# Finer gather groups for the last batch tile, a reordered mid-kernel schedule, and finer hand-offs between layers in the last tile

A Trainium2 kernel in raw Bass, reviewed for correctness before it was run.

## The reference

~~~python
import numpy as np
import jax
import jax.numpy as jnp
def _softmax(x, axis=-1):
    return jax.nn.softmax(x, axis=axis)
def _gelu(x):
    return jax.nn.gelu(x, approximate=True)
def _silu(x):
    return jax.nn.silu(x)
def _sigmoid(x):
    return jax.nn.sigmoid(x)
def _layernorm(x, axis=-1, eps=1e-05):
    m = jnp.mean(x, axis=axis, keepdims=True)
    v = jnp.var(x, axis=axis, keepdims=True)
    return (x - m) / jnp.sqrt(v + eps)
def _scatter_add(tgt, idx, src, axis=0):
    return tgt.at[idx].add(src)
def _segment_sum(src, seg, n):
    return jax.ops.segment_sum(src, seg, n)
kernel_name = 'mk_dlrm_tower_d1_rec_r8_26dd7d'
def setup_inputs(seed: int=0):
    np.random.seed(seed)
    _w = jnp.asarray
    def _rec_inputs():
        import jax
        import jax.numpy as jnp
        _tk = jax.random.key(seed)
        ids = jnp.stack([jax.random.randint(jax.random.fold_in(_tk, 200 + f), (512,), 0, v, jnp.int32) for f, v in enumerate([1250, 1250, 12500, 1000, 1000, 1250, 125000, 1250, 1000, 1250, 1000, 1000, 1250, 12500, 1000, 1250, 12500, 1000, 12500, 1000, 1000, 12500, 12500, 12500, 1000, 1000])], axis=1)
        tbl_0 = 0.05 * jax.random.normal(jax.random.fold_in(_tk, 500 + 0), (1250, 128), jnp.float32)
        tbl_1 = 0.05 * jax.random.normal(jax.random.fold_in(_tk, 500 + 1), (1250, 128), jnp.float32)
        tbl_2 = 0.05 * jax.random.normal(jax.random.fold_in(_tk, 500 + 2), (12500, 128), jnp.float32)
        tbl_3 = 0.05 * jax.random.normal(jax.random.fold_in(_tk, 500 + 3), (1000, 128), jnp.float32)
        tbl_4 = 0.05 * jax.random.normal(jax.random.fold_in(_tk, 500 + 4), (1000, 128), jnp.float32)
        tbl_5 = 0.05 * jax.random.normal(jax.random.fold_in(_tk, 500 + 5), (1250, 128), jnp.float32)
        tbl_6 = 0.05 * jax.random.normal(jax.random.fold_in(_tk, 500 + 6), (125000, 128), jnp.float32)
        tbl_7 = 0.05 * jax.random.normal(jax.random.fold_in(_tk, 500 + 7), (1250, 128), jnp.float32)
        tbl_8 = 0.05 * jax.random.normal(jax.random.fold_in(_tk, 500 + 8), (1000, 128), jnp.float32)
        tbl_9 = 0.05 * jax.random.normal(jax.random.fold_in(_tk, 500 + 9), (1250, 128), jnp.float32)
        tbl_10 = 0.05 * jax.random.normal(jax.random.fold_in(_tk, 500 + 10), (1000, 128), jnp.float32)
        tbl_11 = 0.05 * jax.random.normal(jax.random.fold_in(_tk, 500 + 11), (1000, 128), jnp.float32)
        tbl_12 = 0.05 * jax.random.normal(jax.random.fold_in(_tk, 500 + 12), (1250, 128), jnp.float32)
        tbl_13 = 0.05 * jax.random.normal(jax.random.fold_in(_tk, 500 + 13), (12500, 128), jnp.float32)
        tbl_14 = 0.05 * jax.random.normal(jax.random.fold_in(_tk, 500 + 14), (1000, 128), jnp.float32)
        tbl_15 = 0.05 * jax.random.normal(jax.random.fold_in(_tk, 500 + 15), (1250, 128), jnp.float32)
        tbl_16 = 0.05 * jax.random.normal(jax.random.fold_in(_tk, 500 + 16), (12500, 128), jnp.float32)
        tbl_17 = 0.05 * jax.random.normal(jax.random.fold_in(_tk, 500 + 17), (1000, 128), jnp.float32)
        tbl_18 = 0.05 * jax.random.normal(jax.random.fold_in(_tk, 500 + 18), (12500, 128), jnp.float32)
        tbl_19 = 0.05 * jax.random.normal(jax.random.fold_in(_tk, 500 + 19), (1000, 128), jnp.float32)
        tbl_20 = 0.05 * jax.random.normal(jax.random.fold_in(_tk, 500 + 20), (1000, 128), jnp.float32)
        tbl_21 = 0.05 * jax.random.normal(jax.random.fold_in(_tk, 500 + 21), (12500, 128), jnp.float32)
        tbl_22 = 0.05 * jax.random.normal(jax.random.fold_in(_tk, 500 + 22), (12500, 128), jnp.float32)
        tbl_23 = 0.05 * jax.random.normal(jax.random.fold_in(_tk, 500 + 23), (12500, 128), jnp.float32)
        tbl_24 = 0.05 * jax.random.normal(jax.random.fold_in(_tk, 500 + 24), (1000, 128), jnp.float32)
        tbl_25 = 0.05 * jax.random.normal(jax.random.fold_in(_tk, 500 + 25), (1000, 128), jnp.float32)
        _rk = jax.random.fold_in(_tk, 7)
        r_dense_features = -0.000520686 + 1.00062 * jax.random.normal(jax.random.fold_in(_rk, 101), (512, 128), jnp.float32)
        W_top1 = 0.0405887 * jax.random.normal(jax.random.fold_in(_tk, 801), (607, 512), jnp.float32)
        W_top2 = 0.0441942 * jax.random.normal(jax.random.fold_in(_tk, 802), (512, 256), jnp.float32)
        W_top3 = 0.0625 * jax.random.normal(jax.random.fold_in(_tk, 803), (256, 1), jnp.float32)
        b_top1 = jnp.zeros((512,), jnp.float32)
        b_top2 = jnp.zeros((256,), jnp.float32)
        return (r_dense_features, ids, tbl_0, tbl_1, tbl_2, tbl_3, tbl_4, tbl_5, tbl_6, tbl_7, tbl_8, tbl_9, tbl_10, tbl_11, tbl_12, tbl_13, tbl_14, tbl_15, tbl_16, tbl_17, tbl_18, tbl_19, tbl_20, tbl_21, tbl_22, tbl_23, tbl_24, tbl_25, W_top1, b_top1, W_top2, b_top2, W_top3)
    r_dense_features, ids, tbl_0, tbl_1, tbl_2, tbl_3, tbl_4, tbl_5, tbl_6, tbl_7, tbl_8, tbl_9, tbl_10, tbl_11, tbl_12, tbl_13, tbl_14, tbl_15, tbl_16, tbl_17, tbl_18, tbl_19, tbl_20, tbl_21, tbl_22, tbl_23, tbl_24, tbl_25, W_top1, b_top1, W_top2, b_top2, W_top3 = _rec_inputs()
    def _L0_rec_setup():
        import jax, jax.numpy as jnp
        import numpy as np
        F = 26
        N = F + 1
        _TRIU_I, _TRIU_J = np.triu_indices(N, k=1)
        key = jax.random.key(seed)
        k1, k2 = jax.random.split(key)
        B, D = (2048, 128)
        dense_features = jax.random.normal(k1, (B, D), dtype=jnp.float32)
        sparse_features = jax.random.normal(k2, (B, F, D), dtype=jnp.float32)
        return {'dense_features': dense_features, 'sparse_features': sparse_features}
    _L0_rec_all = _L0_rec_setup()
    _L0_rec_in = {k: v for k, v in _L0_rec_all.items() if k in ()}
    del _L0_rec_all
    return {'r_dense_features': r_dense_features, 'ids': ids, 'tbl_0': tbl_0, 'tbl_1': tbl_1, 'tbl_2': tbl_2, 'tbl_3': tbl_3, 'tbl_4': tbl_4, 'tbl_5': tbl_5, 'tbl_6': tbl_6, 'tbl_7': tbl_7, 'tbl_8': tbl_8, 'tbl_9': tbl_9, 'tbl_10': tbl_10, 'tbl_11': tbl_11, 'tbl_12': tbl_12, 'tbl_13': tbl_13, 'tbl_14': tbl_14, 'tbl_15': tbl_15, 'tbl_16': tbl_16, 'tbl_17': tbl_17, 'tbl_18': tbl_18, 'tbl_19': tbl_19, 'tbl_20': tbl_20, 'tbl_21': tbl_21, 'tbl_22': tbl_22, 'tbl_23': tbl_23, 'tbl_24': tbl_24, 'tbl_25': tbl_25, 'W_top1': W_top1, 'b_top1': b_top1, 'W_top2': W_top2, 'b_top2': b_top2, 'W_top3': W_top3}
def reference(r_dense_features, ids, tbl_0, tbl_1, tbl_2, tbl_3, tbl_4, tbl_5, tbl_6, tbl_7, tbl_8, tbl_9, tbl_10, tbl_11, tbl_12, tbl_13, tbl_14, tbl_15, tbl_16, tbl_17, tbl_18, tbl_19, tbl_20, tbl_21, tbl_22, tbl_23, tbl_24, tbl_25, W_top1, b_top1, W_top2, b_top2, W_top3):
    import jax
    import jax.numpy as jnp
    def _L0_rec_ref(dense_features, sparse_features):
        import jax, jax.numpy as jnp
        import numpy as np
        F = 26
        N = F + 1
        _TRIU_I, _TRIU_J = np.triu_indices(N, k=1)
        combined = jnp.concatenate([dense_features[:, None, :], sparse_features], axis=1)
        interactions = jnp.einsum('bnd,bmd->bnm', combined, combined)
        interactions_flat = interactions[:, _TRIU_I, _TRIU_J]
        return jnp.concatenate([dense_features, interactions_flat], axis=1)
    e = jnp.stack([tbl_0[ids[:, 0]], tbl_1[ids[:, 1]], tbl_2[ids[:, 2]], tbl_3[ids[:, 3]], tbl_4[ids[:, 4]], tbl_5[ids[:, 5]], tbl_6[ids[:, 6]], tbl_7[ids[:, 7]], tbl_8[ids[:, 8]], tbl_9[ids[:, 9]], tbl_10[ids[:, 10]], tbl_11[ids[:, 11]], tbl_12[ids[:, 12]], tbl_13[ids[:, 13]], tbl_14[ids[:, 14]], tbl_15[ids[:, 15]], tbl_16[ids[:, 16]], tbl_17[ids[:, 17]], tbl_18[ids[:, 18]], tbl_19[ids[:, 19]], tbl_20[ids[:, 20]], tbl_21[ids[:, 21]], tbl_22[ids[:, 22]], tbl_23[ids[:, 23]], tbl_24[ids[:, 24]], tbl_25[ids[:, 25]]], axis=1)
    z = _L0_rec_ref(r_dense_features, e)
    z = z.reshape(z.shape[0], -1)
    h = jnp.concatenate([z, r_dense_features], axis=1)
    h = jnp.maximum(h @ W_top1 + b_top1, 0.0)
    h = jnp.maximum(h @ W_top2 + b_top2, 0.0)
    y = h @ W_top3
    return y
_drawn_inputs = setup_inputs
def setup_inputs(seed=0):
    import zlib
    import numpy as np
    out = dict(_drawn_inputs(seed))
    spreads = {'b_top1': (0.0, 0.1), 'b_top2': (0.0, 0.1)}
    factors = {}
    for name, (base, spread) in spreads.items():
        noise = np.random.default_rng([zlib.crc32(name.encode()), seed]).standard_normal(out[name].shape)
        drawn = base * np.exp(spread * noise) if base else spread * noise
        out[name] = jnp.asarray(drawn.astype(out[name].dtype))
    for name, factor in factors.items():
        out[name] = (out[name] * factor).astype(out[name].dtype)
    return out
~~~

## The kernel before

This version passed the check below.

~~~python
from contextlib import ExitStack
import numpy as np
import concourse.bass as bass
from concourse import mybir
ALU = mybir.AluOpType
ACT = mybir.ActivationFunctionType
F32 = mybir.dt.float32
F32R = mybir.dt.float32r
BF16 = mybir.dt.bfloat16
I32 = mybir.dt.int32
I16 = mybir.dt.int16
P = 128
B = 512
D = 128
F = 26
N = F + 1
NPAD = 32
RUN = 2
TILES = B // P
BANK = 512
H1, H2 = 512, 256
M1, M2 = H1 // P, H2 // P
ONEHOT_TABLES = [4, 10, 11, 17, 19, 20, 24, 25, 3, 8, 14]
VP = 125
CHUNKS = [8] * 11
CH = max(CHUNKS)
SIZES = sorted(set(CHUNKS))
FIRST_COLUMN = {c: sum(x + 1 for x in SIZES if x < c) for c in SIZES}
ROW_COLUMNS = sum(c + 1 for c in SIZES)
UNITS = [[0], [1, 2], [3, 4], [5, 6], [7, 8], [9, 10]]
UNIT_OF = [u for u, members in enumerate(UNITS) for _ in members]
COMPARED = [CHUNKS[members[0]] - 1 for members in UNITS]
BEFORE_UNIT = [sum(COMPARED[:u]) for u in range(len(UNITS))]
UNIT_RING = 2
IDROW_RING = 3
SLOTS = max(CHUNKS[members[0]] * len(members) for members in UNITS)
assert sum(UNITS, []) == list(range(len(CHUNKS))) and all(len({CHUNKS[h] for h in m}) == 1 for m in UNITS)
LOW_BEFORE = []
_owed = []
for _u, _members in enumerate(UNITS):
    _end = COMPARED[_u]
    _places = {_c: [(h, half) for h in _owed] for half, _c in enumerate((3, 4))}
    for _c, half in ((4 if _u == 1 else _end, 0), (_end, 1)):
        _places[_c] = _places.get(_c, []) + [(_members[0], half)]
    LOW_BEFORE.append(_places)
    _owed = _members[1:]
LOW_AT_END = [(h, half) for h in _owed for half in range(2)]
VP_A = VP // 16 * 16
NOH = len(ONEHOT_TABLES)
TABLE_RING = 4
WORK_RING = 2
ROWS_RING = 2
HALF = B // 2
LOOKUPS = [(h, 0, B) for h in range(NOH - 2)]
LOOKUPS += [(h, a, a + HALF) for a in (0, HALF) for h in (NOH - 2, NOH - 1)]
FIRST_HALF_UP_TO = NOH
GATHERED = [f for f in range(F) if f not in ONEHOT_TABLES]
ORDER = [0] + [f + 1 for f in ONEHOT_TABLES] + [f + 1 for f in GATHERED]
FIRST_GATHERED = 1 + NOH
GROUP_SIZES = [4, 4, 4, 3]
GROUP_STARTS = [sum(GROUP_SIZES[:i]) for i in range(len(GROUP_SIZES))]
GROUPS = [(t, i, k) for t in range(TILES) for i, k in zip(GROUP_STARTS, GROUP_SIZES)]
assert sum(GROUP_SIZES) == len(GATHERED)
AFTER_LOOKUP = [[], [], [], [0], [1], [2], [3], [4], [5], [6], [7]]
LOOKED_UP_BESIDE = sum(len(gs) for gs in AFTER_LOOKUP)
assert sum(AFTER_LOOKUP, []) == list(range(LOOKED_UP_BESIDE)) and len(AFTER_LOOKUP) == FIRST_HALF_UP_TO
GROUPS_UP_TO = [sum(t <= tile for t, _, _ in GROUPS) for tile in range(TILES)]
WARM_UP = 13
GATHERS_PER_LOOKUP = 3
GATHERS_AHEAD = 6
HIGH, LOW = PARTS = range(2)
def rounded(h, half):
    return h + 1 + (half if h == 0 else 1)
TRI = 3
TRIANGLE = []
_at = 0
for _i in range(0, N, TRI):
    TRIANGLE.append((_i, N - 1 - _i, _at))
    _at += TRI * (N - 1 - _i)
ZC = -(-_at // P)
ZUSED = _at
CHUNK_ENDS = [min(r for r, (_, n, at) in enumerate(TRIANGLE) if at + TRI * n >= min((c + 1) * P, ZUSED)) for c in range(ZC)]
QUARTERS = 4
SPQ = NPAD // QUARTERS
def packed_w1(w1):
    first_row = [D + sum(N - 1 - a for a in range(i)) for i in range(N)]
    packed = np.zeros((ZC * P, H1), w1.dtype)
    for i, length, at in TRIANGLE:
        for u in range(TRI):
            for k, other in enumerate(ORDER[i + u + 1:]):
                low, high = sorted((ORDER[i + u], other))
                packed[at + u * length + k] = w1[first_row[low] + high - low - 1]
    chunks = list(packed.reshape(ZC, P, H1)) + [w1[0:D], w1[w1.shape[0] - D:]]
    return np.ascontiguousarray(np.stack(chunks, axis=1))
def build(nc, dense_by_column, ids, ids_by_table, tables, w1, w2, columns, identity, out):
    with ExitStack() as ctx:
        def sb(name, shape, dt):
            return ctx.enter_context(nc.sbuf_tensor(name, shape, dt))
        def sem(name):
            return ctx.enter_context(nc.semaphore(name))
        ident_sb = sb("ident_sb", [P, P], F32)
        row_id = sb("row_id", [P, ROW_COLUMNS], F32)
        distance = sb("distance", [VP, 2, B], F32)
        first_abs = sb("first_abs", [P, 1], F32)
        ident = ident_sb[:, :]
        zeros = sb("zeros", [P, BANK], BF16)
        ids_sb = sb("ids_sb", [P, TILES, F], I32)
        dense_sb = sb("dense_sb", [D, B], F32)
        rows_sb = sb("rows_sb", [P, ROWS_RING, len(GATHERED), D], F32)
        xt = sb("xt", [P, B // RUN, N, RUN], F32)
        table_sb = sb("table_sb", [P, TABLE_RING, CH * D], F32)
        parts_sb = [sb(f"part{i}_sb", [VP, WORK_RING, CH * D], F32R) for i in PARTS]
        idrow = sb("idrow", [P, IDROW_RING, 2, B], I16)
        onehot = sb("onehot", [VP, UNIT_RING, SLOTS, B], F32R)
        zz = table_sb[:, 0, 0:(N + 1) * NPAD].rearrange("p (m n) -> p m n", n=NPAD)
        z = sb("z", [P, ZC * P], F32)
        zt = table_sb[:, 1, 0:2 * ZC * P].rearrange("p (t c b) -> p t c b", t=2, c=ZC)
        h1 = table_sb[:, 2, 0:2 * H1].rearrange("p (t m b) -> p t m b", t=2, m=M1)
        h2 = table_sb[:, 3, 0:TILES * H2].rearrange("p (t m b) -> p t m b", t=TILES, m=M2)
        w1_sb = sb("w1_sb", [P, ZC + 2, H1], F32)
        w1d = sb("w1d", [P, H1], F32)
        w2_sb = sb("w2_sb", [P, M1, H2], F32)
        columns_sb = sb("columns_sb", [P, M1 + 2 * M2], F32)
        b1_sb = columns_sb[:, 0:M1]
        b2_sb = columns_sb[:, M1:M1 + M2]
        w3_sb = columns_sb[:, M1 + M2:M1 + 2 * M2]
        y_sb = sb("y_sb", [P, P], F32)
        def bank(name, banks=1):
            return ctx.enter_context(nc.psum_tensor(name, [P, banks, BANK], F32))
        ps_a = bank("ps_a", 2)
        ps_rows = bank("ps_rows", 2)
        ps_gram = bank("ps_gram", 2)
        ps_z = bank("ps_z")
        ps_h2 = bank("ps_h2")
        SPB = NPAD // 2
        ids_landed = sem("ids_landed")
        ident_landed = sem("ident_landed")
        row_id_ready = sem("row_id_ready")
        dense_landed = sem("dense_landed")
        w1_landed = sem("w1_landed")
        layers_landed = sem("layers_landed")
        idrow_landed = [sem(f"idrow_landed{i}") for i in range(IDROW_RING)]
        table_landed = [sem(f"table_landed{i}") for i in range(TABLE_RING)]
        group_landed = [sem(f"group_landed{g}") for g in range(len(GROUPS))]
        zeros_ready = sem("zeros_ready")
        gram_zeroed = sem("gram_zeroed")
        w1d_summed = sem("w1d_summed")
        onehot_ready = sem("onehot_ready")
        last_onehot_ready = sem("last_onehot_ready")
        dense_copied = sem("dense_copied")
        distance_ready = sem("distance_ready")
        part_ready = [sem(f"part{i}_ready") for i in PARTS]
        lookup_done = sem("lookup_done")
        lookup_copied = sem("lookup_copied")
        group_turned = sem("group_turned")
        group_copied = sem("group_copied")
        gram_done = sem("gram_done")
        blocks_turned = sem("blocks_turned")
        triangle_packed = sem("triangle_packed")
        z_turned = sem("z_turned")
        z_copied = sem("z_copied")
        last_packed = sem("last_packed")
        last_turned = sem("last_turned")
        last_copied = sem("last_copied")
        h1_done = sem("h1_done")
        h1_low_ready = sem("h1_low_ready")
        h1_high_ready = sem("h1_high_ready")
        h2_done = sem("h2_done")
        h2_ready = sem("h2_ready")
        y_done = sem("y_done")
        y_copied = sem("y_copied")
        stored = sem("stored")
        def unit_onehot(u, c):
            members = UNITS[u]
            chunks = CHUNKS[members[0]]
            slots = onehot[:, u % UNIT_RING, 0:len(members) * chunks, :]
            return slots.rearrange("p (i c) b -> p i c b", c=chunks)[:, :, c, :]
        def diagonal(i, length):
            flat, step = zz[:, :, :].rearrange("p m n -> p (m n)"), NPAD + 1
            first = i * step + 1
            return flat[:, first:first + TRI * step].rearrange("p (r l) -> p r l", r=TRI)[:, :, 0:length]
        def h1_block(t, m):
            return ps_a[:, m // 2, (m % 2) * P:(m % 2 + 1) * P]
        def h2_block(t, m):
            if t == TILES - 1:
                return ps_rows[:, m, 0:P]
            return ps_h2[:, 0, m * P:(m + 1) * P]
        def last_z(c):
            return ps_gram[:, c - 1, 0:P] if c else ps_z[:, 0, 0:P]
        def y_row(t):
            return ps_h2[NPAD * t:NPAD * t + 1, 0, H2:H2 + P]
        def load_ids(queue, u):
            first, n = UNITS[u][0], len(UNITS[u])
            queue.dma_start(idrow[:, u % IDROW_RING, 0:n, :], ids_by_table[:, first:first + n, :]) \
                 .then_inc(idrow_landed[u % IDROW_RING], 16)
        def load_first_table(queue, a, b):
            n = CHUNKS[0] * D
            rows = tables[ONEHOT_TABLES[0]].rearrange("(p c) d -> p (c d)", c=CHUNKS[0])
            queue.dma_start(table_sb[a:b, 0, 0:n], rows[a:b, :]).then_inc(table_landed[0], 16)
        block = ctx.enter_context(nc.Block())
        @block.sync
        def _(sp):
            def load_table(h):
                s, f = h % TABLE_RING, ONEHOT_TABLES[h]
                u = UNIT_OF[h]
                if h == UNITS[u][0]:
                    if u >= IDROW_RING:
                        sp.wait_ge(onehot_ready, BEFORE_UNIT[u - IDROW_RING] + COMPARED[u - IDROW_RING])
                        sp.wait_ge(distance_ready, u - IDROW_RING + 1)
                    load_ids(sp, u)
                if h >= TABLE_RING:
                    sp.wait_ge(part_ready[LOW], 2 * (h - TABLE_RING + 1))
                n = CHUNKS[h] * D
                rows = tables[f].rearrange("(p c) d -> p (c d)", c=CHUNKS[h])
                sp.dma_start(table_sb[0:VP_A, s, 0:n], rows[0:VP_A, :]).then_inc(table_landed[s], 16)
                sp.dma_start(table_sb[VP_A:VP, s, 0:n], rows[VP_A:VP, :]).then_inc(table_landed[s], 16)
            sp.dma_start(ids_sb[:, :, :], ids).then_inc(ids_landed, 16)
            load_first_table(sp, 0, VP_A)
            sp.wait_ge(idrow_landed[0], 16)
            for h in range(1, TABLE_RING):
                load_table(h)
            sp.dma_start(dense_sb[:, :], dense_by_column).then_inc(dense_landed, 16)
            sp.dma_start(ident_sb[:, :], identity).then_inc(ident_landed, 16)
            for h in range(TABLE_RING, NOH):
                load_table(h)
            sp.dma_start(w1_sb[:, :, :], w1).then_inc(w1_landed, 16)
            sp.dma_start(w2_sb[:, :, :], w2).then_inc(layers_landed, 16)
            sp.dma_start(columns_sb[:, :], columns).then_inc(layers_landed, 16)
            sp.wait_ge(y_copied, TILES)
            sp.dma_start(out.rearrange("(t p) o -> t (o p)", p=P), y_sb[0:P:NPAD, :]).then_inc(stored, 16)
            sp.wait_ge(stored, 16)
        @block.gpsimd
        def _(pool):
            for c in SIZES:
                first = FIRST_COLUMN[c]
                pool.iota(row_id[:, first:first + c], [[1, c]], base=0, channel_multiplier=c,
                          allow_small_or_imprecise_dtypes=True).then_inc(row_id_ready, 1)
                pool.iota(row_id[:, first + c:first + c + 1], [[1, 1]], base=1 - c, channel_multiplier=-c,
                          allow_small_or_imprecise_dtypes=True).then_inc(row_id_ready, 1)
            pool.wait_ge(ids_landed, 16)
            for g, (t, first, n) in enumerate(GROUPS):
                if t >= ROWS_RING:
                    pool.wait_ge(group_turned, g - ROWS_RING * len(GROUP_SIZES) + 1)
                for k in range(first, first + n):
                    f = GATHERED[k]
                    issued = t * len(GATHERED) + k
                    if issued >= GATHERS_AHEAD and (issued - GATHERS_AHEAD) % GATHERS_PER_LOOKUP == 0:
                        lookups = (issued - GATHERS_AHEAD) // GATHERS_PER_LOOKUP + 1
                        pool.wait_ge(lookup_done, min(lookups, len(LOOKUPS)))
                    pool.indirect_dma_start(
                        rows_sb[:, t % ROWS_RING, k, :], None, tables[f],
                        bass.IndirectOffsetOnAxis(ids_sb[:, t, f:f + 1], 0),
                    ).then_inc(group_landed[g], 16)
        @block.tensor
        def _(pe):
            def lookup(i, quarters=range(4)):
                h, a, b = LOOKUPS[i]
                w, chunks, u = h % WORK_RING, CHUNKS[h], UNIT_OF[h]
                member = h - UNITS[u][0]
                if i >= 2 and 0 in quarters:
                    pe.wait_ge(lookup_copied, i - 1)
                for half in range(2):
                    for part in PARTS:
                        if 2 * half + part not in quarters:
                            continue
                        if part == HIGH:
                            pe.wait_ge(part_ready[HIGH], rounded(h, half))
                        else:
                            pe.wait_ge(part_ready[LOW], 2 * h + 1 + half)
                        for c in range(half * chunks // 2, (half + 1) * chunks // 2):
                            if part == HIGH and c < chunks - 1:
                                pe.wait_ge(onehot_ready, BEFORE_UNIT[u] + c + 1)
                            elif part == HIGH:
                                pe.wait_ge(last_onehot_ready, u + 1)
                            last = pe.matmul(ps_a[:, i % 2, a:b], parts_sb[part][:, w, c * D:(c + 1) * D],
                                             unit_onehot(u, c)[:, member, a:b], start=(part == HIGH and c == 0),
                                             stop=(part == LOW and c == chunks - 1))
                if 3 in quarters:
                    last.then_inc(lookup_done, 1)
            def turn_group(g):
                t, first, n = GROUPS[g]
                if g >= 2:
                    pe.wait_ge(group_copied, g - 1)
                if g == 0:
                    pe.wait_ge(ident_landed, 16)
                pe.wait_ge(group_landed[g], 16 * n)
                for slot in range(n):
                    last = pe.transpose(ps_rows[:, g % 2, slot * P:(slot + 1) * P],
                                        rows_sb[:, t % ROWS_RING, first + slot, :], ident)
                last.then_inc(group_turned, 1)
            def gram(t, quarter):
                half, first = divmod(quarter * SPQ, SPB)
                if quarter == 0:
                    pe.wait_ge(group_copied, GROUPS_UP_TO[t])
                    pe.wait_ge(lookup_copied, FIRST_HALF_UP_TO if t < TILES // 2 else len(LOOKUPS))
                    if t == 0:
                        pe.wait_ge(dense_copied, 1)
                        pe.wait_ge(gram_zeroed, 1)
                    else:
                        pe.wait_ge(blocks_turned, t)
                for s in range(first, first + SPQ):
                    for j in range(P // NPAD):
                        b = t * P + j * NPAD + half * SPB + s
                        x = xt[:, b // RUN, :, b % RUN]
                        last = pe.matmul(ps_gram[j * NPAD:j * NPAD + N, half, s * N:(s + 1) * N], x, x,
                                         start=True, stop=True)
                if quarter == QUARTERS - 1:
                    last.then_inc(gram_done, 1)
            def turn_z(t):
                pe.wait_ge(triangle_packed, t + 1)
                if t:
                    pe.wait_ge(z_copied, t)
                for c in range(ZC):
                    last = pe.transpose(ps_z[:, 0, c * P:(c + 1) * P], z[:, c * P:(c + 1) * P], ident)
                last.then_inc(z_turned, 1)
            def turn_last_z(c):
                pe.wait_ge(last_packed, c + 1)
                if c == 0:
                    pe.wait_ge(z_copied, TILES - 1)
                pe.transpose(last_z(c), z[:, c * P:(c + 1) * P], ident).then_inc(last_turned, 1)
            def layer1_last_pairs(c):
                t = TILES - 1
                pe.wait_ge(last_copied, c + 1)
                for m in range(M1):
                    last = pe.matmul(h1_block(t, m), w1_sb[:, c, m * P:(m + 1) * P],
                                     zt[:, t % 2, c, :], start=False, stop=(c == ZC - 1), skip_group_check=True)
                    if c == ZC - 1 and m % 2:
                        last.then_inc(h1_done, 1)
            def layer1_dense(t, k):
                if k == 0 and t == 0:
                    pe.wait_ge(w1d_summed, 1)
                    pe.wait_ge(lookup_copied, len(LOOKUPS))
                if t:
                    pe.wait_ge(h1_high_ready if k else h1_low_ready, t)
                for m in range(2 * k, 2 * k + 2):
                    pe.matmul(h1_block(t, m), w1d[:, m * P:(m + 1) * P],
                              dense_sb[:, t * P:(t + 1) * P], start=(m % 2 == 0), stop=False, skip_group_check=True)
            def layer1_pairs(t, m):
                if m == 0:
                    if t == 0:
                        pe.wait_ge(w1_landed, 16)
                    pe.wait_ge(z_copied, t + 1)
                for c in range(ZC):
                    last = pe.matmul(h1_block(t, m), w1_sb[:, c, m * P:(m + 1) * P],
                                     zt[:, t % 2, c, :], start=False, stop=(c == ZC - 1), skip_group_check=True)
                if m % 2:
                    last.then_inc(h1_done, 1)
            def layer2(t, half):
                if half == 0:
                    pe.wait_ge(layers_landed, 32)
                    if t:
                        pe.wait_ge(h2_ready, M2 * t)
                pe.wait_ge(h1_high_ready if half else h1_low_ready, t + 1)
                for k in range(half * M1 // 2, (half + 1) * M1 // 2):
                    for m in range(M2):
                        last = pe.matmul(h2_block(t, m), w2_sb[:, k, m * P:(m + 1) * P], h1[:, t % 2, k, :],
                                         start=(k == 0 and m == 0), stop=(k == M1 - 1), skip_group_check=True)
                if half:
                    last.then_inc(h2_done, 1)
            def layer2_last():
                t = TILES - 1
                for half, ready in enumerate((h1_low_ready, h1_high_ready)):
                    pe.wait_ge(ready, t + 1)
                    for m in range(M2):
                        for k in range(half * M1 // 2, (half + 1) * M1 // 2):
                            last = pe.matmul(h2_block(t, m), w2_sb[:, k, m * P:(m + 1) * P], h1[:, t % 2, k, :],
                                             start=(k == 0), stop=(k == M1 - 1))
                        if half:
                            last.then_inc(h2_done, 1)
            def layer3(tiles):
                for k in range(M2):
                    if tiles[-1] == TILES - 1:
                        pe.wait_ge(h2_ready, M2 * (TILES - 1) + k + 1)
                    elif k == 0:
                        pe.wait_ge(h2_ready, M2 * (tiles[-1] + 1))
                    for t in tiles:
                        last = pe.matmul(y_row(t), w3_sb[:, k:k + 1], h2[:, t, k, :],
                                         start=(k == 0), stop=(k == M2 - 1))
                last.then_inc(y_done, 1)
            pe.wait_ge(zeros_ready, 1)
            for _ in range(WARM_UP):
                pe.matmul(ps_z[:, 0, :], zeros[:, 0:P], zeros[:, :], start=True, stop=True)
            for i in range(FIRST_HALF_UP_TO):
                lookup(i)
                for g in AFTER_LOOKUP[i]:
                    turn_group(g)
            lookup(FIRST_HALF_UP_TO, [0, 1])
            gram(0, 0)
            lookup(FIRST_HALF_UP_TO, [2, 3])
            gram(0, 1)
            lookup(FIRST_HALF_UP_TO + 1, [0, 1])
            gram(0, 2)
            gram(0, 3)
            lookup(FIRST_HALF_UP_TO + 1, [2, 3])
            turn_group(8)
            layer1_dense(0, 0)
            layer1_dense(0, 1)
            turn_z(0)
            turn_group(9)
            gram(1, 0)
            layer1_pairs(0, 0)
            layer1_pairs(0, 1)
            gram(1, 1)
            layer1_pairs(0, 2)
            layer1_pairs(0, 3)
            gram(1, 2)
            layer2(0, 0)
            gram(1, 3)
            layer2(0, 1)
            layer1_dense(1, 0)
            layer1_dense(1, 1)
            turn_group(10)
            turn_z(1)
            turn_group(11)
            gram(2, 0)
            layer1_pairs(1, 0)
            layer1_pairs(1, 1)
            gram(2, 1)
            layer1_pairs(1, 2)
            layer1_pairs(1, 3)
            gram(2, 2)
            layer2(1, 0)
            gram(2, 3)
            layer2(1, 1)
            layer1_dense(2, 0)
            layer1_dense(2, 1)
            turn_group(12)
            turn_z(2)
            turn_group(13)
            layer1_pairs(2, 0)
            layer1_pairs(2, 1)
            turn_group(14)
            layer1_pairs(2, 2)
            turn_group(15)
            layer1_pairs(2, 3)
            gram(3, 0)
            gram(3, 1)
            layer2(2, 0)
            layer1_dense(3, 0)
            gram(3, 2)
            gram(3, 3)
            layer2(2, 1)
            layer1_dense(3, 1)
            for c in range(ZC):
                turn_last_z(c)
            for c in range(ZC):
                layer1_last_pairs(c)
            layer3(range(TILES - 1))
            layer2_last()
            layer3([TILES - 1])
        @block.vector
        def _(dve):
            dve.memset(zeros[:, :], 0.0).then_inc(zeros_ready, 1)
            dve.memset(ps_gram[:, :, 0:SPB * N], 0.0).then_inc(gram_zeroed, 1)
            dve.wait_ge(row_id_ready, 2 * len(SIZES))
            def compare(u):
                members, w = UNITS[u], u % IDROW_RING
                n = len(members)
                dve.wait_ge(idrow_landed[w], 16 * (u // IDROW_RING + 1))
                if u >= UNIT_RING:
                    dve.wait_ge(lookup_done, UNITS[u - UNIT_RING][-1] + 1)
                first = FIRST_COLUMN[CHUNKS[members[0]]]
                for c in range(COMPARED[u]):
                    for h, half in LOW_BEFORE[u].get(c, []):
                        make_low(h, half)
                    dve.tensor_scalar(unit_onehot(u, c), idrow[0:VP, w, 0:n, :],
                                      row_id[0:VP, first + c:first + c + 1], None, ALU.is_equal).then_inc(onehot_ready, 1)
                for h, half in LOW_BEFORE[u].get(COMPARED[u], []):
                    make_low(h, half)
            def make_low(h, half):
                s, w, middle = h % TABLE_RING, h % WORK_RING, CHUNKS[h] // 2 * D
                columns = slice(middle, CHUNKS[h] * D) if half else slice(0, middle)
                dve.wait_ge(part_ready[HIGH], rounded(h, half))
                dve.tensor_tensor(parts_sb[LOW][:, w, columns], table_sb[0:VP, s, columns],
                                  parts_sb[HIGH][:, w, columns].bitcast(F32), ALU.subtract).then_inc(part_ready[LOW], 1)
            for u in range(len(UNITS)):
                compare(u)
            for h, half in LOW_AT_END:
                make_low(h, half)
            dve.wait_ge(part_ready[LOW], 2 * NOH)
            dve.memset(z[:, ZUSED:], 0.0)
            dve.wait_ge(w1_landed, 16)
            dve.tensor_tensor(w1d[:, :], w1_sb[:, ZC, :], w1_sb[:, ZC + 1, :], ALU.add).then_inc(w1d_summed, 1)
            def pack(t):
                dve.wait_ge(gram_done, t + 1)
                if t:
                    dve.wait_ge(triangle_packed, t)
                blocks = ps_gram[:, :, 0:SPB * N].rearrange("p k (s m) -> p m k s", m=N)
                dve.transpose(zz[:, 0:N, :], blocks).then_inc(blocks_turned, 1)
                dve.wait_ge(blocks_turned, t + 1)
                if t:
                    dve.wait_ge(z_turned, t)
                for r, (i, length, at) in enumerate(TRIANGLE):
                    last = dve.tensor_copy(
                        z[:, at:at + TRI * length].rearrange("p (r l) -> p r l", r=TRI),
                        diagonal(i, length))
                    if t == TILES - 1 and r in CHUNK_ENDS:
                        last.then_inc(last_packed, 1)
                if t < TILES - 1:
                    last.then_inc(triangle_packed, 1)
            def relu1_high(t):
                dve.wait_ge(h1_done, 2 * (t + 1))
                if t == 0:
                    dve.wait_ge(layers_landed, 32)
                if t >= 2:
                    dve.wait_ge(h2_done, t - 1)
                for m in range(M1 // 2, M1):
                    last = dve.tensor_scalar(h1[:, t % 2, m, :], h1_block(t, m),
                                             b1_sb[:, m:m + 1], 0.0, ALU.add, ALU.max)
                last.then_inc(h1_high_ready, 1)
            pack(0)
            relu1_high(0)
            pack(1)
            relu1_high(1)
            pack(2)
            relu1_high(2)
            pack(3)
            relu1_high(3)
        @block.scalar
        def _(act):
            def round_table(h):
                s, w = h % TABLE_RING, h % WORK_RING
                act.wait_ge(table_landed[s], 32 * (h // TABLE_RING + 1))
                if h >= WORK_RING:
                    act.wait_ge(lookup_done, h - WORK_RING + 1)
                n = CHUNKS[h] * D
                for first, end in ((0, n // 2), (n // 2, n)) if h == 0 else ((0, n),):
                    act.copy(parts_sb[HIGH][:, w, first:end], table_sb[0:VP, s, first:end]).then_inc(part_ready[HIGH], 1)
            def last_onehot(u):
                members, w = UNITS[u], u % IDROW_RING
                n, chunks = len(members), CHUNKS[members[0]]
                negated = FIRST_COLUMN[chunks] + chunks
                act.wait_ge(idrow_landed[w], 16 * (u // IDROW_RING + 1))
                if u:
                    act.wait_ge(last_onehot_ready, u)
                act.activation(distance[:, 0:n, :], idrow[0:VP, w, 0:n, :], ACT.Abs, bias=row_id[0:VP, negated:negated + 1]) \
                   .then_inc(distance_ready, 1)
                if u >= UNIT_RING:
                    act.wait_ge(lookup_done, UNITS[u - UNIT_RING][-1] + 1)
                act.wait_ge(distance_ready, u + 1)
                act.activation(unit_onehot(u, chunks - 1), distance[:, 0:n, :], ACT.Relu, bias=1.0, scale=-1.0) \
                   .then_inc(last_onehot_ready, 1)
            def copy_lookup(i):
                h, a, b = LOOKUPS[i]
                act.wait_ge(lookup_done, i + 1)
                act.copy(xt[:, a // RUN:b // RUN, 1 + h, :],
                         ps_a[:, i % 2, a:b].rearrange("p (q r) -> p q r", r=RUN)).then_inc(lookup_copied, 1)
            def copy_group(g):
                t, first, n = GROUPS[g]
                slots = slice(FIRST_GATHERED + first, FIRST_GATHERED + first + n)
                act.wait_ge(group_turned, g + 1)
                act.copy(xt[:, t * P // RUN:(t + 1) * P // RUN, slots, :].rearrange("p q n r -> p n q r"),
                         ps_rows[:, g % 2, 0:n * P].rearrange("p (n q r) -> p n q r", n=n, r=RUN)).then_inc(group_copied, 1)
            def copy_z(t):
                act.wait_ge(z_turned, t + 1)
                if t >= 2:
                    act.wait_ge(h1_done, 2 * (t - 1))
                act.copy(zt[:, t % 2, :, :], ps_z[:, 0, 0:ZC * P].rearrange("p (c b) -> p c b", c=ZC)).then_inc(z_copied, 1)
            def copy_last_z(c):
                act.wait_ge(last_turned, c + 1)
                if c == 0:
                    act.wait_ge(h1_done, 2 * (TILES - 2))
                act.copy(zt[:, (TILES - 1) % 2, c, :], last_z(c)).then_inc(last_copied, 1)
            def relu1_low(t):
                act.wait_ge(h1_done, 2 * t + 1)
                if t == 0:
                    act.wait_ge(layers_landed, 32)
                if t >= 2:
                    act.wait_ge(h2_done, t - 1)
                for m in range(M1 // 2):
                    last = act.activation(h1[:, t % 2, m, :], h1_block(t, m), ACT.Relu, bias=b1_sb[:, m:m + 1])
                last.then_inc(h1_low_ready, 1)
            def relu2(t):
                for m in range(M2):
                    act.wait_ge(h2_done, t + 1 + (m if t == TILES - 1 else 0))
                    act.activation(h2[:, t, m, :], h2_block(t, m), ACT.Relu, bias=b2_sb[:, m:m + 1]) \
                       .then_inc(h2_ready, 1)
            def copy_y(t):
                act.wait_ge(y_done, 2 if t == TILES - 1 else 1)
                act.copy(y_sb[NPAD * t:NPAD * t + 1, :], y_row(t)).then_inc(y_copied, 1)
            load_ids(act, 0)
            load_first_table(act, VP_A, VP)
            act.wait_ge(zeros_ready, 1)
            act.activation(first_abs[:, :], zeros[:, 0:1], ACT.Abs)
            act.wait_ge(row_id_ready, 2 * len(SIZES))
            last_onehot(0)
            for h in range(WORK_RING):
                round_table(h)
            last_onehot(1)
            for h in range(FIRST_HALF_UP_TO):
                copy_lookup(h)
                if h + WORK_RING < NOH:
                    round_table(h + WORK_RING)
                u = UNIT_OF[h]
                if h == UNITS[u][-1] and u + UNIT_RING < len(UNITS):
                    last_onehot(u + UNIT_RING)
                if h == WORK_RING:
                    act.wait_ge(dense_landed, 16)
                    act.copy(xt[:, :, 0, :], dense_sb[:, :].rearrange("p (q r) -> p q r", r=RUN)).then_inc(dense_copied, 1)
                for g in AFTER_LOOKUP[h]:
                    copy_group(g)
            copy_lookup(FIRST_HALF_UP_TO)
            copy_lookup(FIRST_HALF_UP_TO + 1)
            copy_group(8)
            copy_z(0)
            copy_group(9)
            relu1_low(0)
            relu2(0)
            copy_group(10)
            copy_z(1)
            copy_group(11)
            relu1_low(1)
            relu2(1)
            copy_group(12)
            copy_z(2)
            copy_group(13)
            relu1_low(2)
            copy_group(14)
            copy_group(15)
            relu2(2)
            for c in range(ZC):
                copy_last_z(c)
            relu1_low(3)
            for done in range(TILES - 1):
                copy_y(done)
            relu2(TILES - 1)
            copy_y(TILES - 1)
_INPUTS = [f"tbl_{f}" for f in range(F)]
def kernel(**inputs):
    import concourse.bacc as bacc
    from concourse.bass_utils import run_bass_kernel_spmd
    nc = bacc.Bacc("TRN2", target_bir_lowering=False, num_devices=1)
    arrays = {name: np.ascontiguousarray(inputs[name]) for name in _INPUTS}
    arrays["dense_by_column"] = np.ascontiguousarray(np.asarray(inputs["r_dense_features"]).T)
    ids = np.asarray(inputs["ids"])
    by_table = ids.T[ONEHOT_TABLES].astype(np.int16)
    arrays["ids_by_table"] = np.ascontiguousarray(np.broadcast_to(by_table[None, :, :], (P, NOH, B)))
    arrays["ids"] = np.ascontiguousarray(ids.reshape(TILES, P, F).transpose(1, 0, 2))
    arrays["w1"] = packed_w1(np.asarray(inputs["W_top1"]))
    arrays["w2"] = np.ascontiguousarray(np.asarray(inputs["W_top2"]).reshape(M1, P, H2).transpose(1, 0, 2))
    b1, b2, w3 = (np.asarray(inputs[name]) for name in ("b_top1", "b_top2", "W_top3"))
    arrays["columns"] = np.ascontiguousarray(
        np.concatenate([b1.reshape(M1, P).T, b2.reshape(M2, P).T, w3.reshape(M2, P).T], axis=1))
    arrays["identity"] = np.eye(P, dtype=np.float32)
    a = {name: nc.dram_tensor(name, x.shape, mybir.dt.from_np(x.dtype), kind="ExternalInput").ap()
         for name, x in arrays.items()}
    out = nc.dram_tensor("y", (B, 1), F32, kind="ExternalOutput").ap()
    build(nc, a["dense_by_column"], a["ids"], a["ids_by_table"], [a[f"tbl_{f}"] for f in range(F)],
          a["w1"], a["w2"], a["columns"], a["identity"], out)
    result = run_bass_kernel_spmd(nc, [arrays], core_ids=[0])
    return result.results[0]["y"]
~~~

## The change

The version shortens the tail of the last batch tile. Its final gather group is split in two so the last transposes start earlier, and group transposes, Gram quarters and copies are moved to fill waits on TensorE and ScalarE. In the last tile, layer 1 signals each 128-row block as it finishes, the ReLUs follow block by block, and layer 2 starts as soon as the first block is ready. Layer 3 of the first three tiles moves ahead of the last tile's `layer1_last_pairs`.

~~~diff
--- before.py
+++ after.py
@@ -57,11 +57,14 @@
 GATHERED = [f for f in range(F) if f not in ONEHOT_TABLES]
 ORDER = [0] + [f + 1 for f in ONEHOT_TABLES] + [f + 1 for f in GATHERED]
 FIRST_GATHERED = 1 + NOH
 GROUP_SIZES = [4, 4, 4, 3]
-GROUP_STARTS = [sum(GROUP_SIZES[:i]) for i in range(len(GROUP_SIZES))]
-GROUPS = [(t, i, k) for t in range(TILES) for i, k in zip(GROUP_STARTS, GROUP_SIZES)]
-assert sum(GROUP_SIZES) == len(GATHERED)
+LAST_GROUP_SIZES = [4, 4, 4, 2, 1]
+SIZES_OF_TILE = [GROUP_SIZES] * (TILES - 1) + [LAST_GROUP_SIZES]
+GROUPS = [(t, sum(sizes[:i]), k) for t, sizes in enumerate(SIZES_OF_TILE) for i, k in enumerate(sizes)]
+assert all(sum(sizes) == len(GATHERED) for sizes in SIZES_OF_TILE)
+FREED_BY = {g: max(e for e, (s, j, m) in enumerate(GROUPS) if s == t - ROWS_RING and j < i + k)
+            for g, (t, i, k) in enumerate(GROUPS) if t >= ROWS_RING}
 AFTER_LOOKUP = [[], [], [], [0], [1], [2], [3], [4], [5], [6], [7]]
 LOOKED_UP_BESIDE = sum(len(gs) for gs in AFTER_LOOKUP)
 assert sum(AFTER_LOOKUP, []) == list(range(LOOKED_UP_BESIDE)) and len(AFTER_LOOKUP) == FIRST_HALF_UP_TO
 GROUPS_UP_TO = [sum(t <= tile for t, _, _ in GROUPS) for tile in range(TILES)]
@@ -239,9 +242,9 @@
                           allow_small_or_imprecise_dtypes=True).then_inc(row_id_ready, 1)
             pool.wait_ge(ids_landed, 16)
             for g, (t, first, n) in enumerate(GROUPS):
                 if t >= ROWS_RING:
-                    pool.wait_ge(group_turned, g - ROWS_RING * len(GROUP_SIZES) + 1)
+                    pool.wait_ge(group_turned, FREED_BY[g] + 1)
                 for k in range(first, first + n):
                     f = GATHERED[k]
                     issued = t * len(GATHERED) + k
                     if issued >= GATHERS_AHEAD and (issued - GATHERS_AHEAD) % GATHERS_PER_LOOKUP == 0:
@@ -323,9 +326,9 @@
                 pe.wait_ge(last_copied, c + 1)
                 for m in range(M1):
                     last = pe.matmul(h1_block(t, m), w1_sb[:, c, m * P:(m + 1) * P],
                                      zt[:, t % 2, c, :], start=False, stop=(c == ZC - 1), skip_group_check=True)
-                    if c == ZC - 1 and m % 2:
+                    if c == ZC - 1:
                         last.then_inc(h1_done, 1)
             def layer1_dense(t, k):
                 if k == 0 and t == 0:
                     pe.wait_ge(w1d_summed, 1)
@@ -358,16 +361,19 @@
                 if half:
                     last.then_inc(h2_done, 1)
             def layer2_last():
                 t = TILES - 1
-                for half, ready in enumerate((h1_low_ready, h1_high_ready)):
-                    pe.wait_ge(ready, t + 1)
+                for k in range(M1 // 2):
+                    pe.wait_ge(h1_low_ready, t + k + 1)
                     for m in range(M2):
-                        for k in range(half * M1 // 2, (half + 1) * M1 // 2):
-                            last = pe.matmul(h2_block(t, m), w2_sb[:, k, m * P:(m + 1) * P], h1[:, t % 2, k, :],
-                                             start=(k == 0), stop=(k == M1 - 1))
-                        if half:
-                            last.then_inc(h2_done, 1)
+                        pe.matmul(h2_block(t, m), w2_sb[:, k, m * P:(m + 1) * P], h1[:, t % 2, k, :],
+                                  start=(k == 0), stop=False)
+                pe.wait_ge(h1_high_ready, t + 1)
+                for m in range(M2):
+                    for k in range(M1 // 2, M1):
+                        last = pe.matmul(h2_block(t, m), w2_sb[:, k, m * P:(m + 1) * P], h1[:, t % 2, k, :],
+                                         start=False, stop=(k == M1 - 1))
+                    last.then_inc(h2_done, 1)
             def layer3(tiles):
                 for k in range(M2):
                     if tiles[-1] == TILES - 1:
                         pe.wait_ge(h2_ready, M2 * (TILES - 1) + k + 1)
@@ -389,51 +395,52 @@
             lookup(FIRST_HALF_UP_TO, [2, 3])
             gram(0, 1)
             lookup(FIRST_HALF_UP_TO + 1, [0, 1])
             gram(0, 2)
+            lookup(FIRST_HALF_UP_TO + 1, [2, 3])
             gram(0, 3)
-            lookup(FIRST_HALF_UP_TO + 1, [2, 3])
             turn_group(8)
             layer1_dense(0, 0)
             layer1_dense(0, 1)
+            gram(1, 0)
             turn_z(0)
             turn_group(9)
-            gram(1, 0)
             layer1_pairs(0, 0)
             layer1_pairs(0, 1)
             gram(1, 1)
             layer1_pairs(0, 2)
             layer1_pairs(0, 3)
             gram(1, 2)
+            turn_group(10)
             layer2(0, 0)
             gram(1, 3)
             layer2(0, 1)
+            turn_group(11)
             layer1_dense(1, 0)
             layer1_dense(1, 1)
-            turn_group(10)
             turn_z(1)
-            turn_group(11)
             gram(2, 0)
             layer1_pairs(1, 0)
             layer1_pairs(1, 1)
             gram(2, 1)
+            turn_group(12)
             layer1_pairs(1, 2)
             layer1_pairs(1, 3)
             gram(2, 2)
             layer2(1, 0)
             gram(2, 3)
             layer2(1, 1)
+            turn_group(13)
             layer1_dense(2, 0)
             layer1_dense(2, 1)
-            turn_group(12)
             turn_z(2)
-            turn_group(13)
+            turn_group(14)
             layer1_pairs(2, 0)
             layer1_pairs(2, 1)
-            turn_group(14)
             layer1_pairs(2, 2)
             turn_group(15)
             layer1_pairs(2, 3)
+            turn_group(16)
             gram(3, 0)
             gram(3, 1)
             layer2(2, 0)
             layer1_dense(3, 0)
@@ -442,11 +449,11 @@
             layer2(2, 1)
             layer1_dense(3, 1)
             for c in range(ZC):
                 turn_last_z(c)
+            layer3(range(TILES - 1))
             for c in range(ZC):
                 layer1_last_pairs(c)
-            layer3(range(TILES - 1))
             layer2_last()
             layer3([TILES - 1])
         @block.vector
         def _(dve):
@@ -497,8 +504,16 @@
                     if t == TILES - 1 and r in CHUNK_ENDS:
                         last.then_inc(last_packed, 1)
                 if t < TILES - 1:
                     last.then_inc(triangle_packed, 1)
+            def relu1_last_high():
+                t = TILES - 1
+                dve.wait_ge(h2_done, t - 1)
+                for m in range(M1 // 2, M1):
+                    dve.wait_ge(h1_done, 2 * t + m + 1)
+                    last = dve.tensor_scalar(h1[:, t % 2, m, :], h1_block(t, m),
+                                             b1_sb[:, m:m + 1], 0.0, ALU.add, ALU.max)
+                last.then_inc(h1_high_ready, 1)
             def relu1_high(t):
                 dve.wait_ge(h1_done, 2 * (t + 1))
                 if t == 0:
                     dve.wait_ge(layers_landed, 32)
@@ -514,9 +529,9 @@
             relu1_high(1)
             pack(2)
             relu1_high(2)
             pack(3)
-            relu1_high(3)
+            relu1_last_high()
         @block.scalar
         def _(act):
             def round_table(h):
                 s, w = h % TABLE_RING, h % WORK_RING
@@ -569,8 +584,15 @@
                     act.wait_ge(h2_done, t - 1)
                 for m in range(M1 // 2):
                     last = act.activation(h1[:, t % 2, m, :], h1_block(t, m), ACT.Relu, bias=b1_sb[:, m:m + 1])
                 last.then_inc(h1_low_ready, 1)
+            def relu1_last_low():
+                t = TILES - 1
+                act.wait_ge(h2_done, t - 1)
+                for m in range(M1 // 2):
+                    act.wait_ge(h1_done, 2 * t + m + 1)
+                    act.activation(h1[:, t % 2, m, :], h1_block(t, m), ACT.Relu, bias=b1_sb[:, m:m + 1]) \
+                       .then_inc(h1_low_ready, 1)
             def relu2(t):
                 for m in range(M2):
                     act.wait_ge(h2_done, t + 1 + (m if t == TILES - 1 else 0))
                     act.activation(h2[:, t, m, :], h2_block(t, m), ACT.Relu, bias=b2_sb[:, m:m + 1]) \
@@ -604,26 +626,27 @@
             copy_group(8)
             copy_z(0)
             copy_group(9)
             relu1_low(0)
+            copy_group(10)
             relu2(0)
-            copy_group(10)
+            copy_group(11)
             copy_z(1)
-            copy_group(11)
             relu1_low(1)
+            copy_group(12)
             relu2(1)
-            copy_group(12)
+            copy_group(13)
             copy_z(2)
-            copy_group(13)
+            copy_group(14)
             relu1_low(2)
-            copy_group(14)
             copy_group(15)
+            copy_group(16)
             relu2(2)
             for c in range(ZC):
                 copy_last_z(c)
-            relu1_low(3)
             for done in range(TILES - 1):
                 copy_y(done)
+            relu1_last_low()
             relu2(TILES - 1)
             copy_y(TILES - 1)
 _INPUTS = [f"tbl_{f}" for f in range(F)]
 def kernel(**inputs):
~~~

## The check

The check is the build for the chip, then a run in the instruction-level simulator with its race detector on. The run must end, and the outputs must be finite and agree with the reference within bounds. The ways it can end:

A. it passes
B. a data race: two accesses to the same memory (SBUF, PSUM or DRAM) that nothing orders, a PSUM bank conflict among them
C. a semaphore race: a wait that different increments can meet, or an increment or clear that is not ordered with a wait and can change what the wait sees
D. deadlock or hang: instructions wait on each other for ever, whether the build finds the cycle, the simulator stops, or the run times out
E. NaN or inf turns up in an output or on the way
F. wrong values: finite, but they differ from the reference by more than the check allows
G. a read of memory that was never written or still holds another tile's data, or an access out of bounds
H. the build refuses the kernel: no space, an operand or instruction that the hardware rules do not allow, or a check of the builder such as low-precision accumulation
I. the chip stops the program with an error

## The review, before the run

**Gather groups.** `GROUPS` now has 17 entries; tile 3 is groups 12..16 with sizes 4, 4, 4, 2, 1. `GROUPS_UP_TO` is [4, 8, 12, 17]. `FREED_BY` is 0, 1, 2, 3 for groups 8..11 and 4, 5, 6, 7, 7 for groups 12..16. Each `rows_sb` slot is therefore overwritten only after its transpose (`pool.wait_ge(group_turned, FREED_BY[g] + 1)`). Group 16 with n=1 gives valid shapes. Safe.

**`ps_rows`.** `turn_group(g)` waits `group_copied` g-1, so the previous user of bank g%2 has been copied, group 16 included. `layer2_last` reuses both banks after `gram(3, 0)` waited `group_copied` 17. Safe.

**Deadlock.** The new PE order was walked against the ACT and DVE orders.
- `turn_group(10)` needs 9 copies; ACT has done `copy_group(8)`.
- `gram(2, 0)` needs 12 copies; ACT reaches `copy_group(11)` after `relu2(0)`, whose `h2_done` 1 is already issued.
- `turn_group(16)` needs 15 copies, and `copy_group(14)` precedes `relu1_low(2)`.
- `gram(3, 0)` needs 17 copies, and ACT gets there with `h1_done` 5 and `h2_done` 1.
- `layer3(range(TILES - 1))` needs `h2_ready` 6, from `relu2(2)`, which comes before `copy_last_z`.

No cycle was found.

**Counts.**
- `h1_done` is 6 after tile 2, then 7, 8, 9, 10; the waits `2 * t + m + 1` are 7, 8 on ACT and 9, 10 on DVE.
- `h1_low_ready` reaches 4 and 5, matching `t + k + 1`.
- `h1_high_ready` reaches 4.
- `h2_done` reaches 4 and 5, and `h2_ready` 7 and 8.
- `y_done` reaches 2.
- Each of these semaphores has one producing engine.

**SBUF reuse.** `h1[:, 1]` is rewritten after `h2_done` 2, and `zt[:, 1]` after `h1_done` 4. Safe.

**Earlier `gram(1, 0)`.** It still waits `blocks_turned` 1, so DVE has finished reading `ps_gram`. Safe.

**`layer2_last`.** The two accumulations interleave, but `h2_block(3, m)` puts them in different banks. Starts and stops are right. `layer3` of tiles 0..2 writes `ps_h2` after `relu2(2)`, and ACT copies it after `y_done`. Safe.

**Least trusted: `ps_a` in the last tile.** `h1_block` is `ps_a[:, m // 2, (m % 2) * P:(m % 2 + 1) * P]`, so blocks 0 and 1 share one bank and blocks 2 and 3 share the other. The old increment, `if c == ZC - 1 and m % 2:`, fired only when a whole bank was finished. The new one fires for every m.

On the last trip (c=2) the PE order is m=0 (7), m=1 (8), m=2 (9), m=3 (10). At 7 ACT passes `act.wait_ge(h1_done, 2 * t + m + 1)` and reads bank 0, columns 0..127. PE has no wait before the m=1 matmul, which writes bank 0, columns 128..255, on the same partitions.

At 9 DVE likewise reads bank 1, columns 0..127, while the m=3 matmul writes columns 128..255. Nothing orders either pair. An ACT read of 128 columns and the fp32 matmul behind it are close enough in time to overlap.

The Trainium skill's "PSUM — Partial Sum Buffer" says that a TensorE write and a ScalarE or VectorE access to the same bank and quadrant collide even at disjoint columns. The engines must therefore be ordered per bank, not per address.

Everywhere else the kernel keeps to whole banks. `last_z` spreads three chunks over three banks, and `h2_block` gives the last tile one bank per m. Tiles 0..2 signal `h1_done` per bank. The only doubt is whether the race detector works by bank or by bytes; by bytes the two accesses are disjoint and the values would be right.

**Numerics.** Sums keep the same operands and order per output, so wrong values are unlikely.

A 0.21, B 0.71, C 0.01, D 0.02, E 0.005, F 0.015, G 0.01, H 0.01, I 0.01

Forecast: B

## The result

The version failed with a data race.

~~~text
PsumBankConflict: PSUM bank conflict (core 0): Activation READ(ps_a) and the earlier PE WRITE(ps_a) both use PSUM bank 0, partitions 0-31, and nothing orders them: the earlier instruction is PE instruction #897 and engine Activation is only synchronized with PE instructions through #896. Two engines may not access one 2048-byte PSUM bank within the same 32-partition quadrant at the same time, reads included and whether or not their bytes overlap (here partitions 0-127 on PE and 0-127 on Activation): the bank is one single-ported RAM per partition and the hardware does not arbitrate. On trn2 the NEFF runs to completion and NRT reports TRAINIUM_NC_ERROR_TYPE_PSUM_COLLISION (NRT_EXEC_COMPLETED_WITH_ERR, code 1004), a colliding read can return corrupted data and a colliding Activation or DVE write is mostly dropped; measured for every pairing of a PE write, an Activation read or write and a DVE read or write in one block, clean across quadrants and across banks. Order the two with a semaphore wait, or put them on different banks. (neuron-cc's scheduler fences such pairs, in a pass concourse does not run; Tile serializes the accesses to each PSUM bank.)
Prior Instruction I-1461 :  PE Matmult out=[dt.float32@ps_a_set+128:[[1024, 128], [1, 128]]] in=[dt.float32@table_sb_set+1664:[[4096, 128], [1, 128]], dt.float32@w1_sb_set+1152:[[2560, 128], [1, 128]]] start_tensor_calc=False stop_tensor_calc=True tile_size=(128, 128) tile_position=(0, 0)  update:S[h1_done]++1
Current Instruction I-1833 : ACT Activation wait:S[h1_done]>=7 out=[dt.float32@table_sb_set+2560:[[4096, 128], [1, 128]]] in=[dt.float32@ps_a_set:[[1024, 128], [1, 128]], dt.float32@columns_sb_set:[[8, 128], [1, 1]], 1, 0] func=ActivationFunctionType.Relu  update:S[h1_low_ready]++1
~~~

## The repair

A later version passed the same check. Against the failing version:

~~~diff
--- before.py
+++ after.py
@@ -327,7 +327,7 @@
                 for m in range(M1):
                     last = pe.matmul(h1_block(t, m), w1_sb[:, c, m * P:(m + 1) * P],
                                      zt[:, t % 2, c, :], start=False, stop=(c == ZC - 1), skip_group_check=True)
-                    if c == ZC - 1:
+                    if c == ZC - 1 and m % 2:
                         last.then_inc(h1_done, 1)
             def layer1_dense(t, k):
                 if k == 0 and t == 0:
@@ -505,14 +505,6 @@
                         last.then_inc(last_packed, 1)
                 if t < TILES - 1:
                     last.then_inc(triangle_packed, 1)
-            def relu1_last_high():
-                t = TILES - 1
-                dve.wait_ge(h2_done, t - 1)
-                for m in range(M1 // 2, M1):
-                    dve.wait_ge(h1_done, 2 * t + m + 1)
-                    last = dve.tensor_scalar(h1[:, t % 2, m, :], h1_block(t, m),
-                                             b1_sb[:, m:m + 1], 0.0, ALU.add, ALU.max)
-                last.then_inc(h1_high_ready, 1)
             def relu1_high(t):
                 dve.wait_ge(h1_done, 2 * (t + 1))
                 if t == 0:
@@ -530,7 +522,7 @@
             pack(2)
             relu1_high(2)
             pack(3)
-            relu1_last_high()
+            relu1_high(3)
         @block.scalar
         def _(act):
             def round_table(h):
@@ -587,9 +579,9 @@
                 last.then_inc(h1_low_ready, 1)
             def relu1_last_low():
                 t = TILES - 1
+                act.wait_ge(h1_done, 2 * t + 1)
                 act.wait_ge(h2_done, t - 1)
                 for m in range(M1 // 2):
-                    act.wait_ge(h1_done, 2 * t + m + 1)
                     act.activation(h1[:, t % 2, m, :], h1_block(t, m), ACT.Relu, bias=b1_sb[:, m:m + 1]) \
                        .then_inc(h1_low_ready, 1)
             def relu2(t):
~~~

## Which parts matter

Each of these was run through the same check:

- only the part of the repair at lines 330 to 330 (from `if c == ZC - 1:`) of the failing version: deadlocked ("DeadlockException: Deadlock detected! / simulate(): machine quiescent with 34 timeline(s) still parked — deadlock: /   core 0 I-1471: parked on DeviceAcquire { device: Engine { engine: PE, component: WAIT_STAGE }, role: OTHER, parts: DeviceParts { mask: 65535, mode: 0 } }")
- only the part of the repair at lines 533 to 533 (from `relu1_last_high()`) of the failing version: failed with a data race, as before
- only the part of the repair at lines 590 to 592 (from `act.wait_ge(h2_done, t - 1)`) of the failing version: failed with a data race, as before
- the repair without its part at lines 330 to 330 (from `if c == ZC - 1:`) of the failing version: failed with a data race, as before
- the repair without its part at lines 508 to 515 (from `def relu1_last_high():`) of the failing version: passed the check
- the repair without its part at lines 590 to 592 (from `act.wait_ge(h2_done, t - 1)`) of the failing version: passed the check

## Why

**The cause.** `h1_block` returns `ps_a[:, m // 2, (m % 2) * P:(m % 2 + 1) * P]`, so blocks 0 and 1 of layer 1 share PSUM bank 0 of `ps_a`, and blocks 2 and 3 share bank 1. Before the change, `layer1_last_pairs` incremented `h1_done` only under `if c == ZC - 1 and m % 2:`, that is, when a whole bank was finished. The change made the condition `if c == ZC - 1:`, and the new `relu1_last_low` and `relu1_last_high` wait block by block with `2 * t + m + 1`.

**The order of events.** After three tiles `h1_done` stands at 6. On the last chunk (c = 2, since `ZC` is 3) PE issues m = 0, which raises it to 7, and then m = 1 with no wait between them. ACT's wait for m = 0 is 2·3 + 0 + 1 = 7, so it is released by the m = 0 matmul alone. It then reads bank 0, columns 0 to 127, while the m = 1 matmul may be writing columns 128 to 255 of that bank on the same partitions.

The message shows this pair. The PE write is at `ps_a_set+128` with weights at `w1_sb_set+1152`, which is 2·512 + 128, so c = 2 and m = 1. The ACT read is at `ps_a_set`, carries `wait:S[h1_done]>=7` and writes at 2560 = 2·1024 + 512, which is block 0 of the last tile. ACT is synchronized through PE #896, and the write is #897.

By the same reasoning DVE, released at 9, may read block 2 in bank 1 while m = 3 writes there. The message does not show that pair.

**What the repair does.** Two parts carry it.
- Line 330 restores `if c == ZC - 1 and m % 2:`. The value 7 again means that both blocks of bank 0 are written, and 8 means both of bank 1. The full repair without this part raced as before.
- Line 533 calls `relu1_high(3)`, which waits for 8. With line 330 alone the count stops at 8. `relu1_last_high()` is DVE's last call, and its first `h1_done` wait is 9, which no increment supplies. On PE, `layer1_last_pairs` comes before `layer2_last`. There PE waits for `h1_high_ready` 4, which only that DVE call would raise. That run deadlocked with a PE instruction parked.

Line 533 alone raced: ACT's wait at 7 still covered only m = 0, and DVE's wait at 8 then covered neither block of bank 1. The part at 590 to 592 alone raced too: ACT's wait at 7 again covered only m = 0.

Two parts are not needed. Lines 508 to 515 only delete a function that is no longer called, and the repair passed without that deletion. The repair also passed without 590 to 592: the kept waits of 7 and 8 are then safe, and block 1 merely waits longer than it must. Lines 330 and 533 with nothing else should pass; that pair is not run.

This is a cure, not a silencing: every ACT or DVE read of a `ps_a` bank in the last tile now follows the last PE write to it. The regrouped gathers, the new PE and ACT orders, the per-block `h1_low_ready` and `layer2_last` all stay in the passing version and have nothing to do with the fault.

**Not settled.** Whether the DVE pair would have been reported once the ACT pair was fixed is not shown. Nor is which pair each of the later racing runs reported. The alternative of keeping the per-block hand-off with one bank per block is not run.

## On a chip

It can do harm on a chip: the Trainium skill's "PSUM — Partial Sum Buffer" reports that a TensorE write meeting a ScalarE or VectorE access in the same bank and quadrant raises a collision error even at disjoint columns, with colliding reads mostly returning wrong data. Whether these two instructions overlap in time on a given run depends on timing that nothing shown measures.

## The review in hindsight

The review was right in letter and in place. The deciding step was to map blocks to banks and then look at the next PE instruction: "PE has no wait before the m=1 matmul, which writes bank 0, columns 128..255, on the same partitions." It gave the values 7, 8, 9 and 10, and the reported pair is the one it listed first.

Two small weaknesses remain. It called the accesses "close enough in time to overlap" without any figure; the tool objected to the missing order, not to a measured overlap. It also left 0.21 for a pass on the doubt whether the detector works by bank or by bytes. The message says that it works by bank and quadrant, "whether or not their bytes overlap".

No run contradicts its walk through gather groups, counts and engine order; apart from the `h1_done` increments and waits, that code is in the version that passed. One step is incomplete: before `copy_group(16)` ACT also runs `relu2(1)`, which waits for `h2_done` 2, but PE has already issued that in `layer2(1, 1)`.

## What to carry to other kernels

When a semaphore increment moves from once per PSUM bank to once per block, list which blocks share a bank and what the producer writes next. A reader released by the first block must be ordered against every later write to the same bank and quadrant, even if the columns differ. If the increments are made coarser again, recompute every wait on that semaphore: here restoring the increment alone left a wait that could never be met.
